# A change to a kernel

A Trainium2 kernel in raw Bass. Each change is traced through the code before it is run; then its result is given, and at the end why.

## The inputs

The reference program's inputs, by name, type and shape:

~~~text
x: float32 [2, 256, 512]
ctx_4096: float32 [2, 512, 512]
g_xattn: float32 [1]
g_ffn: float32 [1]
L0_xattn_x1_scale: float32 [1]
L0_xattn_x1_zp: float32 [1]
L0_xattn_x2_scale: float32 [1]
L0_xattn_x2_zp: float32 [1]
L0_ffn_w_gate: float32 [1376, 512]
L0_ffn_w_up: float32 [1376, 512]
L0_ffn_w_down: float32 [512, 1376]
~~~

## The kernel

This version passes the check below.

~~~python
from contextlib import ExitStack
import concourse.bass as bass
from concourse import mybir
F32 = mybir.dt.float32
BF16 = mybir.dt.bfloat16
F16 = mybir.dt.float16
I16 = mybir.dt.int16
ALU = mybir.AluOpType
ACT = mybir.ActivationFunctionType
AX_X = mybir.AxisListType.X
P = 128
F16_ZERO = 1536.0
ROUND = 1.5 * 2.0**23 + 0x6600
QMID = 128.0
LEVELS = 127.0
LN_EPS = 1e-5
CLIP = 1e-5
def gated_layer(nc, x, ctx, w_gate_t, w_up_t, w_down_t, params, out):
    B, S, H = x.shape
    K = ctx.shape[1]
    I = w_gate_t.shape[1]
    T = B * S // P
    TB = S // P
    C = H // P
    KC = K // P
    NB = -(-I // P)
    LAST = I - (NB - 1) * P
    IP = NB * P
    G = 3
    GW = -(-I // G)
    R = 5
    LOT = 4
    group = [(j * GW, min(I, (j + 1) * GW)) for j in range(G)]
    W_COUNT = float(I * H)
    assert K == H and H == 512 and LAST % 32 == 0 and TB == 2
    TURNS = [(0, 0), (0, 1), (0, 2), (1, 0), (1, 1), (0, 3), (1, 2), (1, 3)]
    WARM = [31, 16, 10, 6]
    out_part = [(t, 0, H) for t in range(T - 1)] + [(T - 1, 0, H // 2), (T - 1, H // 2, H)]
    down_part = [(0, 4), (4, 8), (8, NB)]
    with ExitStack() as stack:
        def sb(name, shape, dt):
            return stack.enter_context(nc.sbuf_tensor(name, shape, dt))
        def psum(name, shape, dt):
            return stack.enter_context(nc.psum_tensor(name, shape, dt))
        def sem(name):
            return stack.enter_context(nc.semaphore(name))
        prm = sb("prm", [P, 6], F32)
        gates = sb("gates", [P, 2], F32)
        inv_s = sb("inv_s", [P, 2], F32)
        mid_z = sb("mid_z", [P, 2], F32)
        neg_d = sb("neg_d", [P, 2], F32)
        c_attn = sb("c_attn", [P, 2], F32)
        c_mid = sb("c_mid", [P, 2], F32)
        c_kdd = sb("c_kdd", [P, 1], F32)
        tok_rest = sb("tok_rest", [P, T], F32)
        xs = sb("xs", [P, T, H], F32)
        xq32 = sb("xq32", [P, T, H], F32)
        xq16 = sb("xq16", [P, T, H], BF16)
        ctx32 = sb("ctx32", [P, B, KC, H], F32)
        ctxq = sb("ctxq", [P, B, KC, H], BF16)
        p1t = sb("p1t", [P, C, T * P], BF16)
        x2t = sb("x2t", [P, C, T * P], BF16)
        wg32 = sb("wg32", [P, C, I], F32)
        wu32 = sb("wu32", [P, C, I], F32)
        wd32 = sb("wd32", [P, NB, H], F32)
        wgq = sb("wgq", [P, C, I], BF16)
        wuq = sb("wuq", [P, C, I], BF16)
        wdq = sb("wdq", [P, NB, H], BF16)
        gated = sb("gated", [P, T, IP], F32)
        prod_t = sb("prod_t", [P, 2, NB, P], BF16)
        junk_c = sb("junk_c", [P, 1], F32)
        eps_c = sb("eps_c", [P, 1], F32)
        round_c = sb("round_c", [P, 1], F32)
        id_bf = sb("id_bf", [P, P], BF16)
        id_f16 = sb("id_f16", [P, P], F16)
        ones_bf = sb("ones_bf", [P, P], BF16)
        ones_32 = sb("ones_32", [P, P], F32)
        zeros = sb("zeros", [P, 512], BF16)
        stats = sb("stats", [P, 2, T, 6], F32)
        mv = sb("mv", [P, 2, T, 2], F32)
        ln = sb("ln", [P, 2, 8, T], F32)
        amax = sb("amax", [P, T], F32)
        isx = sb("isx", [P, T], F32)
        gated_f = sb("gated_f", [P, T], F32)
        gq = sb("gq", [P, 4, T], F32)
        c_out = sb("c_out", [P, T], F32)
        part = sb("part", [P, 3, C], F32)
        wmean = sb("wmean", [P, 3], F32)
        winv = sb("winv", [P, 3], F32)
        w_gu = sb("w_gu", [P, 1], F32)
        k_down = sb("k_down", [P, 1], F32)
        ring = [psum(f"ring{i}", [P, 512], F32) for i in range(R)]
        bank_t = [psum(f"bank_t{i}", [P, 1024], F16) for i in range(2)]
        bank_o = psum("bank_o", [P, 512], F32)
        col_bank = [bank_o, ring[T]]
        row_bank = ring[T - 1]
        def turned(t, dt):
            return bank_t[t % 2][:].bitcast(dt)[:, 0:C * P]
        prm_in = sem("prm_in")
        x_in = [sem(f"x_in{t}") for t in range(T)]
        ctx_in = [sem(f"ctx_in{i}") for i in range(2 * B)]
        w_in = [[sem(f"w{n}_in{i}") for i in range(C if n < 2 else len(down_part))] for n in range(3)]
        out_done = sem("out_done")
        consts_ready = sem("consts_ready")
        zeros_ready = sem("zeros_ready")
        pool_step = sem("pool_step")
        tanh_ready = sem("tanh_ready")
        prm_ready = sem("prm_ready")
        dve_step = sem("dve_step")
        var_ready = sem("var_ready")
        root_ready = sem("root_ready")
        norm1_ready = sem("norm1_ready")
        x_rounded = sem("x_rounded")
        x_rounded_act = sem("x_rounded_act")
        ctx_rounded_act = sem("ctx_rounded_act")
        ctx_rounded_pool = sem("ctx_rounded_pool")
        ctxq_ready = sem("ctxq_ready")
        xq_ready = sem("xq_ready")
        turned_ready = sem("turned_ready")
        p1t_ready = sem("p1t_ready")
        col_sums = sem("col_sums")
        row_sums = sem("row_sums")
        tok_rest_ready = sem("tok_rest_ready")
        rest_ready = sem("rest_ready")
        x_rest_dve = sem("x_rest_dve")
        x_rest_pool = sem("x_rest_pool")
        attn_ready = sem("attn_ready")
        x1_ready = sem("x1_ready")
        centred = sem("centred")
        x2_rounded = sem("x2_rounded")
        turned2_ready = sem("turned2_ready")
        x2t_ready = sem("x2t_ready")
        part_ready = sem("part_ready")
        total_ready = sem("total_ready")
        winv_ready = sem("winv_ready")
        w_rounded = [sem(f"w{n}_rounded") for n in range(2)]
        w_rounded_pool = [sem(f"w{n}_rounded_pool") for n in range(3)]
        w_rounded_act = sem("w_rounded_act")
        wq_ready = [sem(f"w{n}q_ready") for n in range(3)]
        gate_ready = sem("gate_ready")
        relu_ready = sem("relu_ready")
        square_ready = sem("square_ready")
        square_pool = sem("square_pool")
        up_ready = sem("up_ready")
        prod_ready = sem("prod_ready")
        pscale_ready = sem("pscale_ready")
        prod_rounded = sem("prod_rounded")
        prod_rounded_dve = sem("prod_rounded_dve")
        prod_turned = sem("prod_turned")
        prod_t_ready = [sem(f"prod_t_ready{h}") for h in range(2)]
        down_ready = sem("down_ready")
        out_ready = sem("out_ready")
        x_dram = x.rearrange("b (t p) h -> p (b t) h", p=P)
        out_dram = out.rearrange("b (t p) h -> p (b t) h", p=P)
        ctx_dram = ctx.rearrange("b (c p) n -> b p c n", p=P)
        gu_dram = [w.rearrange("(c p) i -> c p i", p=P) for w in (w_gate_t, w_up_t)]
        gu_32, gu_q = (wg32, wu32), (wgq, wuq)
        w_q16 = [w[:].bitcast(I16) for w in (wgq, wuq, wdq)]
        def piece(view, n, j):
            if n < 2:
                return view[:, :, group[j][0]:group[j][1]]
            return view[:, down_part[j][0]:down_part[j][1], :]
        def half_ctx(i):
            return i // 2, slice((i % 2) * KC // 2, (i % 2 + 1) * KC // 2)
        def blocks_of_lot(h):
            return (0, LOT) if h == 0 else (LOT, NB)
        round_on = [["dve", "pool", "act"], ["dve", "pool", "dve"], ["pool", "pool", "pool"]]
        sum_on = [["act"] * 4, ["act"] * 4, ["act"] * 3]
        def rounded_before(n, j):
            return round_on[n][:j + 1].count(round_on[n][j])
        def round_weights(eng, n, j):
            return eng.tensor_scalar(piece(w_q16[n], n, j), piece((wg32, wu32, wd32)[n], n, j),
                                     winv[:, n:n + 1], 0.0, ALU.mult, ALU.add)
        def summed(n, i):
            if n < 2:
                return gu_32[n][:, i, :], gu_q[n][:, i, :]
            lo, hi = down_part[i]
            return wd32[:, lo:hi, :], wdq[:, lo:hi, :]
        def weights_landed(eng, n, i):
            eng.wait_ge(w_in[n][i], 32 if (n, i) == (2, len(down_part) - 1) else 16)
        def turn_of(n, t, j):
            return TURNS.index((n, t)) * G + j
        def turn_of_down(t):
            return 2 * T * G + t - 1
        down_bank = [bank_o] + [ring[turn_of_down(t) % R] for t in range(1, T)]
        block = stack.enter_context(nc.Block())
        @block.sync
        def _(sp):
            for t in range(T):
                sp.dma_start(xs[:, t, :], x_dram[:, t, :]).then_inc(x_in[t], 16)
            for i in range(2 * B):
                b, rows = half_ctx(i)
                sp.dma_start(ctx32[:, b, rows, :], ctx_dram[b][:, rows, :]).then_inc(ctx_in[i], 16)
            for n in range(2):
                for c in range(C):
                    sp.dma_start(gu_32[n][:, c, :], gu_dram[n][c]).then_inc(w_in[n][c], 16)
            full = w_down_t[0:(NB - 1) * P].rearrange("(n p) h -> p n h", p=P)
            for i, (lo, hi) in enumerate(down_part):
                end = min(hi, NB - 1)
                sp.dma_start(wd32[:, lo:end, :], full[:, lo:end, :]).then_inc(w_in[2][i], 16)
            sp.dma_start(wd32[0:LAST, NB - 1, :], w_down_t[(NB - 1) * P:I, :]).then_inc(w_in[2][-1], 16)
            for i, (t, lo, hi) in enumerate(out_part):
                sp.wait_ge(out_ready, i + 1)
                sp.dma_start(out_dram[:, t, lo:hi], xs[:, t, lo:hi]).then_inc(out_done, 16)
            sp.wait_ge(out_done, 16 * len(out_part))
        @block.gpsimd
        def _(pool):
            g = nc.gpsimd
            g.memset(eps_c[:], LN_EPS)
            g.memset(round_c[:], ROUND)
            g.memset(part[:], 0.0)
            g.memset(ones_bf[:], 1.0)
            g.memset(id_bf[:], 0.0)
            g.memset(id_f16[:], 0.0)
            g.memset(ones_32[:], 1.0).then_inc(pool_step, 1)
            pool.wait_ge(pool_step, 1)
            for eye in (id_bf, id_f16):
                last = g.affine_select(out=eye[:], in_=eye[:], compare_op=ALU.not_equal, fill=1.0, base=0,
                                       pattern=[[-1, P]], channel_multiplier=1)
            last.then_inc(pool_step, 1)
            pool.wait_ge(pool_step, 2)
            g.memset(wd32[LAST:P, NB - 1, :], 0.0).then_inc(pool_step, 1)
            pool.wait_ge(pool_step, 3)
            for t in range(T):
                last = g.memset(gated[:, t, I:IP], ROUND)
            last.then_inc(consts_ready, 1)
            pool.wait_ge(prm_ready, 1)
            for i in (1, 3):
                b, rows = half_ctx(i)
                pool.wait_ge(ctx_in[i], 16)
                g.tensor_scalar(ctxq[:, b, rows, :].bitcast(I16), ctx32[:, b, rows, :], inv_s[:, 1:2],
                                neg_d[:, 1:2], ALU.mult, ALU.add).then_inc(ctx_rounded_pool, 1)
            for t in range(TB, T):
                pool.wait_ge(rest_ready, t + 1)
                g.tensor_tensor(xs[:, t, :], xs[:, t, :], xq32[:, t, :], ALU.add).then_inc(x_rest_pool, 1)
            for n in range(3):
                pool.wait_ge(winv_ready, n + 1)
                for j in range(len(round_on[n])):
                    if round_on[n][j] == "pool":
                        round_weights(g, n, j).then_inc(w_rounded_pool[n], 1)
            pool.wait_ge(relu_ready, T * G)
            g.tensor_tensor(gated[:, T - 1, 0:I], gated[:, T - 1, 0:I], gated[:, T - 1, 0:I],
                            ALU.mult).then_inc(square_pool, 1)
        @block.scalar
        def _(act):
            s = nc.scalar
            act.dma_start(prm[:], params.partition_broadcast(P)).then_inc(prm_in, 16)
            act.wait_ge(prm_in, 16)
            s.activation(gates[:], prm[:, 0:2], ACT.Tanh).then_inc(tanh_ready, 1)
            act.wait_ge(consts_ready, 1)
            s.activation(junk_c[:], eps_c[:], ACT.Sqrt)
            def sum_weights(n, i):
                weights_landed(act, n, i)
                src, dst = summed(n, i)
                s.activation(dst, src, ACT.Abs, accum_out=part[:, n, i:i + 1]).then_inc(part_ready, 1)
            def round_ctx(i):
                b, rows = half_ctx(i)
                act.wait_ge(ctx_in[i], 16)
                s.activation(ctxq[:, b, rows, :].bitcast(I16), ctx32[:, b, rows, :], ACT.Identity,
                             bias=neg_d[:, 1:2], scale=inv_s[:, 1:2]).then_inc(ctx_rounded_act, 1)
            def zero_point_rest(t):
                act.wait_ge(col_sums, t // TB + 1)
                act.wait_ge(tok_rest_ready, t // TB + 1)
                s.activation(xq32[:, t, :], col_bank[t // TB][:], ACT.Identity, bias=tok_rest[:, t:t + 1],
                             scale=c_mid[:, 0:1]).then_inc(rest_ready, 1)
            def centre(b):
                act.wait_ge(var_ready, b + 2)
                sl = slice(b * TB, (b + 1) * TB)
                s.activation(ln[:, 1, 1, sl], ln[:, 1, 0, sl], ACT.Sqrt).then_inc(root_ready, 1)
                for t in range(b * TB, (b + 1) * TB):
                    s.activation(xq32[:, t, :], xs[:, t, :], ACT.Identity,
                                 bias=ln[:, 1, 2, t:t + 1]).then_inc(centred, 1)
            def gate_relu(t):
                for j, (lo, hi) in enumerate(group):
                    act.wait_ge(gate_ready, t * G + j + 1)
                    s.activation(gated[:, t, lo:hi], ring[turn_of(0, t, j) % R][:, 0:hi - lo],
                                 ACT.Relu).then_inc(relu_ready, 1)
            def gate_square(t):
                act.wait_ge(relu_ready, (t + 1) * G)
                s.activation(gated[:, t, 0:I], gated[:, t, 0:I], ACT.Square).then_inc(square_ready, 1)
            def round_gate(j):
                act.wait_ge(winv_ready, 1)
                s.activation(piece(w_q16[0], 0, j), piece(wg32, 0, j), ACT.Copy,
                             scale=winv[:, 0:1]).then_inc(w_rounded_act, 1)
            def round_product(t):
                act.wait_ge(pscale_ready, t + 1)
                s.activation(gated[:, t, 0:I], gated[:, t, 0:I], ACT.Identity,
                             bias=round_c[:], scale=gq[:, 2, t:t + 1]).then_inc(prod_rounded, 1)
            def keep_product(t, h):
                act.wait_ge(prod_turned, 2 * t + h + 1)
                if h == 0 and t >= 2:
                    act.wait_ge(down_ready, t - 1)
                lo, hi = blocks_of_lot(h)
                s.activation(prod_t[:, t % 2, lo:hi, :],
                             bank_t[h][:, 0:(hi - lo) * P].rearrange("p (n q) -> p n q", q=P),
                             ACT.Copy, bias=-F16_ZERO).then_inc(prod_t_ready[h], 1)
            act.wait_ge(var_ready, 1)
            s.activation(ln[:, 0, 1, :], ln[:, 0, 0, :], ACT.Sqrt).then_inc(root_ready, 1)
            act.wait_ge(prm_ready, 1)
            round_ctx(0)
            act.wait_ge(norm1_ready, 1)
            for t in range(TB, T):
                s.activation(xq16[:, t, :].bitcast(I16), xs[:, t, :], ACT.Identity,
                             bias=ln[:, 0, 6, t:t + 1], scale=ln[:, 0, 5, t:t + 1]).then_inc(x_rounded_act, 1)
            round_ctx(2)
            zero_point_rest(0)
            zero_point_rest(1)
            sum_weights(0, 0)
            zero_point_rest(2)
            zero_point_rest(3)
            sum_weights(0, 1)
            centre(0)
            sum_weights(0, 2)
            sum_weights(0, 3)
            sum_weights(1, 0)
            sum_weights(1, 1)
            round_gate(2)
            centre(1)
            sum_weights(1, 2)
            sum_weights(1, 3)
            gate_relu(0)
            sum_weights(2, 0)
            gate_square(0)
            gate_relu(1)
            gate_relu(2)
            sum_weights(2, 1)
            sum_weights(2, 2)
            gate_square(1)
            gate_square(2)
            gate_relu(3)
            for t in range(T - 1):
                round_product(t)
                keep_product(t, 0)
                keep_product(t, 1)
            keep_product(T - 1, 0)
        @block.vector
        def _(dve):
            v = nc.vector
            steps = [0]
            def mark(ins):
                steps[0] += 1
                ins.then_inc(dve_step, 1)
                return steps[0]
            def link(ins):
                dve.wait_ge(dve_step, mark(ins))
            def stats_of(m, t):
                return mark(v.bn_stats(stats[:, m, t, :], xs[:, t, :]))
            v.memset(zeros[:], 0.0).then_inc(zeros_ready, 1)
            for t in range(TB):
                dve.wait_ge(x_in[t], 16)
                stats_of(0, t)
            dve.wait_ge(prm_in, 16)
            v.reciprocal(inv_s[:], prm[:, 2:4])
            v.tensor_scalar(neg_d[:], prm[:, 4:6], -QMID, None, ALU.add)
            mids = mark(v.tensor_scalar(mid_z[:], prm[:, 4:6], -1.0, QMID, ALU.mult, ALU.add))
            s1s2 = mark(v.tensor_scalar(c_attn[:, 0:1], prm[:, 2:3], prm[:, 3:4], None, ALU.mult))
            dve.wait_ge(dve_step, mids)
            v.tensor_scalar(c_kdd[:], mid_z[:, 0:1], mid_z[:, 1:2], float(K), ALU.mult,
                            ALU.mult).then_inc(prm_ready, 1)
            dve.wait_ge(tanh_ready, 1)
            dve.wait_ge(dve_step, s1s2)
            c_done = mark(v.tensor_tensor(c_attn[:, 1:2], c_attn[:, 0:1], gates[:, 0:1], ALU.mult))
            for t in range(TB, T):
                dve.wait_ge(x_in[t], 16)
                last = stats_of(0, t)
            dve.wait_ge(dve_step, c_done)
            v.tensor_scalar(c_mid[:], mid_z[:], c_attn[:, 1:2], None, ALU.mult)
            v.tensor_tensor(c_kdd[:], c_kdd[:], c_attn[:, 1:2], ALU.mult)
            dve.wait_ge(dve_step, last)
            for t in range(T):
                last = v.bn_aggr(mv[:, 0, t, :], stats[:, 0, t, :])
            link(last)
            def newton(m, sl, between=()):
                w = ln[:, m, :, sl]
                between = list(between)
                def step(ins):
                    n = mark(ins)
                    if between:
                        between.pop(0)()
                    dve.wait_ge(dve_step, n)
                step(v.reciprocal(w[:, 1], w[:, 1]))
                step(v.tensor_tensor(w[:, 3], w[:, 0], w[:, 1], ALU.mult))
                step(v.tensor_tensor(w[:, 3], w[:, 3], w[:, 1], ALU.mult))
                step(v.tensor_scalar(w[:, 3], w[:, 3], -0.5, 1.5, ALU.mult, ALU.add))
                step(v.tensor_tensor(w[:, 3], w[:, 3], w[:, 1], ALU.mult))
            every = slice(0, T)
            v.tensor_scalar(ln[:, 0, 0, :], mv[:, 0, :, 1], LN_EPS, None, ALU.add).then_inc(var_ready, 1)
            dve.wait_ge(root_ready, 1)
            newton(0, every)
            link(v.tensor_scalar(ln[:, 0, 5, :], ln[:, 0, 3, :], inv_s[:, 0:1], None, ALU.mult))
            link(v.tensor_tensor(ln[:, 0, 4, :], ln[:, 0, 5, :], mv[:, 0, :, 0], ALU.mult))
            v.tensor_scalar(ln[:, 0, 6, :], ln[:, 0, 4, :], -1.0, neg_d[:, 0:1], ALU.mult,
                            ALU.add).then_inc(norm1_ready, 1)
            dve.wait_ge(norm1_ready, 1)
            def round_x(t):
                v.tensor_scalar(xq16[:, t, :].bitcast(I16), xs[:, t, :], ln[:, 0, 5, t:t + 1],
                                ln[:, 0, 6, t:t + 1], ALU.mult, ALU.add).then_inc(x_rounded, 1)
            def clip_x(t):
                if t < TB:
                    dve.wait_ge(x_rounded, t + 1)
                else:
                    dve.wait_ge(x_rounded_act, t - TB + 1)
                v.tensor_scalar(xq16[:, t, :], xq16[:, t, :].bitcast(I16), -QMID, QMID - 1.0, ALU.max,
                                ALU.min).then_inc(xq_ready, 1)
            def clip_ctx(i):
                b, rows = half_ctx(i)
                dve.wait_ge((ctx_rounded_act, ctx_rounded_pool)[i % 2], i // 2 + 1)
                v.tensor_scalar(ctxq[:, b, rows, :], ctxq[:, b, rows, :].bitcast(I16), -QMID, QMID - 1.0,
                                ALU.max, ALU.min).then_inc(ctxq_ready, 1)
            def keep_p1t(t):
                dve.wait_ge(turned_ready, t + 1)
                v.tensor_copy(p1t[:, :, t * P:(t + 1) * P],
                              turned(t, BF16).rearrange("p (c q) -> p c q", q=P)).then_inc(p1t_ready, 1)
            def token_rest(b):
                dve.wait_ge(row_sums, b + 1)
                sl = slice(b * TB, (b + 1) * TB)
                v.tensor_scalar(tok_rest[:, sl], row_bank[:, sl], c_mid[:, 1:2], c_kdd[:], ALU.mult,
                                ALU.add).then_inc(tok_rest_ready, 1)
            def add_rest(t):
                dve.wait_ge(rest_ready, t + 1)
                v.tensor_tensor(xs[:, t, :], xs[:, t, :], xq32[:, t, :], ALU.add).then_inc(x_rest_dve, 1)
            def first_residual(t):
                dve.wait_ge(attn_ready, t + 1)
                if t < TB:
                    dve.wait_ge(x_rest_dve, t + 1)
                else:
                    dve.wait_ge(x_rest_pool, t - TB + 1)
                v.scalar_tensor_tensor(out=xs[:, t, :], in0=ring[t][:], scalar=c_attn[:, 1:2],
                                       in1=xs[:, t, :], op0=ALU.mult, op1=ALU.add).then_inc(x1_ready, 1)
            def x1_stats(t):
                dve.wait_ge(x1_ready, t + 1)
                return stats_of(1, t)
            def x1_moments(b, stats_done):
                sl = slice(b * TB, (b + 1) * TB)
                dve.wait_ge(dve_step, stats_done)
                for t in range(b * TB, (b + 1) * TB):
                    last = v.bn_aggr(mv[:, 1, t, :], stats[:, 1, t, :])
                link(last)
                v.tensor_scalar(ln[:, 1, 2, sl], mv[:, 1, sl, 0], -1.0, None, ALU.mult)
                v.tensor_scalar(ln[:, 1, 0, sl], mv[:, 1, sl, 1], LN_EPS, None, ALU.add).then_inc(var_ready, 1)
            def x1_amax(t):
                dve.wait_ge(centred, t + 1)
                return mark(v.tensor_reduce(amax[:, t:t + 1], xq32[:, t, :], AX_X, ALU.max,
                                            apply_absolute_value=True))
            def x1_scales(b, between=()):
                sl = slice(b * TB, (b + 1) * TB)
                w = ln[:, 1, :, sl]
                between = list(between)
                def step(ins):
                    n = mark(ins)
                    if between:
                        between.pop(0)()
                    dve.wait_ge(dve_step, n)
                step(v.tensor_tensor(w[:, 4], amax[:, sl], w[:, 3], ALU.mult))
                step(v.tensor_scalar(w[:, 4], w[:, 4], CLIP, None, ALU.max))
                step(v.reciprocal(w[:, 5], w[:, 4]))
                step(v.scalar_tensor_tensor(out=w[:, 6], in0=w[:, 5], scalar=LEVELS, in1=w[:, 3],
                                            op0=ALU.mult, op1=ALU.mult))
                v.tensor_scalar(isx[:, sl], w[:, 4], 1.0 / LEVELS, None, ALU.mult)
                for t in range(b * TB, (b + 1) * TB):
                    v.tensor_scalar(xq32[:, t, :], xq32[:, t, :], ln[:, 1, 6, t:t + 1], ROUND, ALU.mult,
                                    ALU.add).then_inc(x2_rounded, 1)
            def keep_x2t(t):
                dve.wait_ge(turned2_ready, t + 1)
                v.tensor_scalar(x2t[:, :, t * P:(t + 1) * P],
                                turned(t, F16).rearrange("p (c q) -> p c q", q=P), -F16_ZERO, None,
                                ALU.add).then_inc(x2t_ready, 1)
            def sum_weights(n, i):
                weights_landed(dve, n, i)
                v.tensor_reduce(part[:, n, i:i + 1], summed(n, i)[0],
                                AX_X, ALU.add, apply_absolute_value=True).then_inc(part_ready, 1)
            def weight_scale(n):
                dve.wait_ge(total_ready, n + 1)
                one = slice(n, n + 1)
                link(v.reduce_sum(wmean[:, one], bank_o[:, n * C:(n + 1) * C], AX_X))
                link(v.tensor_scalar(wmean[:, one], wmean[:, one], 1.0 / W_COUNT, CLIP, ALU.mult, ALU.max))
                v.reciprocal(winv[:, one], wmean[:, one]).then_inc(winv_ready, 1)
            def round_piece(n, j):
                dve.wait_ge(winv_ready, n + 1)
                round_weights(v, n, j).then_inc(w_rounded[n], 1)
            def clip_piece(n, j):
                if round_on[n][j] == "act":
                    dve.wait_ge(w_rounded_act, rounded_before(n, j))
                else:
                    dve.wait_ge((w_rounded_pool if round_on[n][j] == "pool" else w_rounded)[n], rounded_before(n, j))
                v.tensor_scalar(piece((wgq, wuq, wdq)[n], n, j), piece(w_q16[n], n, j), -1.0, 1.0, ALU.max,
                                ALU.min).then_inc(wq_ready[n], 1)
            for t in range(TB):
                round_x(t)
            for t in range(TB):
                clip_x(t)
            clip_ctx(0)
            for t in range(TB):
                keep_p1t(t)
            clip_ctx(1)
            for t in range(TB, T):
                clip_x(t)
            token_rest(0)
            for t in range(TB, T):
                keep_p1t(t)
            clip_ctx(2)
            clip_ctx(3)
            for t in range(TB):
                add_rest(t)
            token_rest(1)
            for t in range(TB):
                first_residual(t)
            for t in range(TB):
                last = x1_stats(t)
            x1_moments(0, last)
            first_residual(2)
            dve.wait_ge(root_ready, 2)
            last = []
            newton(1, slice(0, TB), [lambda: first_residual(3), lambda: last.append(x1_stats(2)),
                                     lambda: x1_amax(0), lambda: last.append(x1_amax(1))])
            dve.wait_ge(dve_step, last[1])
            x1_scales(0, [lambda: last.append(x1_stats(3)), lambda: weight_scale(0)])
            x1_moments(1, last[2])
            for t in range(TB):
                keep_x2t(t)
            round_piece(0, 0)
            clip_piece(0, 0)
            clip_piece(0, 1)
            dve.wait_ge(root_ready, 3)
            newton(1, slice(TB, T), [lambda: clip_piece(0, 2), lambda: x1_amax(2),
                                     lambda: last.append(x1_amax(3))])
            dve.wait_ge(dve_step, last[3])
            x1_scales(1)
            weight_scale(1)
            units = [mark(v.tensor_tensor(gated_f[:], isx[:], isx[:], ALU.mult))]
            dve.wait_ge(winv_ready, 2)
            units.append(mark(v.tensor_scalar(w_gu[:], wmean[:, 0:1], wmean[:, 0:1], wmean[:, 1:2], ALU.mult,
                                              ALU.mult)))
            round_piece(1, 0)
            for t in range(TB, T):
                keep_x2t(t)
            dve.wait_ge(dve_step, units[-1])
            units.append(mark(v.scalar_tensor_tensor(out=gated_f[:], in0=gated_f[:], scalar=w_gu[:], in1=isx[:],
                                                     op0=ALU.mult, op1=ALU.mult)))
            clip_piece(1, 0)
            clip_piece(1, 1)
            round_piece(1, 2)
            clip_piece(1, 2)
            dve.wait_ge(dve_step, units[-1])
            def gated_product(t, j):
                lo, hi = group[j]
                dve.wait_ge(up_ready, t * G + j + 1)
                if j == 0:
                    if t < T - 1:
                        dve.wait_ge(square_ready, t + 1)
                    else:
                        dve.wait_ge(square_pool, 1)
                v.tensor_tensor(gated[:, t, lo:hi], ring[turn_of(1, t, j) % R][:, 0:hi - lo],
                                gated[:, t, lo:hi], ALU.mult).then_inc(prod_ready, 1)
            def product_amax(t):
                dve.wait_ge(prod_ready, (t + 1) * G)
                return mark(v.tensor_reduce(gq[:, 0, t:t + 1], gated[:, t, 0:I], AX_X, ALU.max,
                                            apply_absolute_value=True))
            def product_scale(t, between):
                one = slice(t, t + 1)
                n = product_amax(t)
                between[0]()
                dve.wait_ge(dve_step, n)
                n = mark(v.tensor_scalar(gq[:, 0, one], gq[:, 0, one], gated_f[:, one], CLIP, ALU.mult, ALU.max))
                between[1]()
                dve.wait_ge(dve_step, n)
                n = mark(v.reciprocal(gq[:, 1, one], gq[:, 0, one]))
                between[2]()
                dve.wait_ge(dve_step, n)
                v.tensor_scalar(gq[:, 2, one], gq[:, 1, one], gated_f[:, one], LEVELS, ALU.mult,
                                ALU.mult).then_inc(pscale_ready, 1)
            def down_factor(t):
                return mark(v.tensor_scalar(c_out[:, t:t + 1], gq[:, 0, t:t + 1], k_down[:, 0:1], None, ALU.mult))
            def second_residual(i):
                t, lo, hi = out_part[i]
                dve.wait_ge(down_ready, t + 1)
                v.scalar_tensor_tensor(out=xs[:, t, lo:hi], in0=down_bank[t][:, lo:hi], scalar=c_out[:, t:t + 1],
                                       in1=xs[:, t, lo:hi], op0=ALU.mult, op1=ALU.add).then_inc(out_ready, 1)
            for j in range(G):
                gated_product(0, j)
            product_scale(0, [lambda: weight_scale(2), lambda: gated_product(1, 0), lambda: gated_product(1, 1)])
            gated_product(1, 2)
            dve.wait_ge(winv_ready, 3)
            k_done = mark(v.tensor_scalar(k_down[:], wmean[:, 2:3], gates[:, 1:2], 1.0 / LEVELS, ALU.mult,
                                          ALU.mult))
            clip_piece(2, 0)
            product_scale(1, [lambda: gated_product(2, 0), lambda: gated_product(2, 1), lambda: gated_product(2, 2)])
            clip_piece(2, 1)
            clip_piece(2, 2)
            product_scale(2, [lambda: gated_product(3, 0), lambda: gated_product(3, 1), lambda: gated_product(3, 2)])
            dve.wait_ge(dve_step, k_done)
            product_scale(3, [lambda: down_factor(0), lambda: down_factor(1), lambda: down_factor(2)])
            dve.wait_ge(pscale_ready, T)
            v.tensor_scalar(gated[:, T - 1, 0:I], gated[:, T - 1, 0:I], gq[:, 2, T - 1:T],
                            ROUND, ALU.mult, ALU.add).then_inc(prod_rounded_dve, 1)
            last = down_factor(3)
            second_residual(0)
            dve.wait_ge(prod_turned, 2 * T)
            dve.wait_ge(down_ready, T - 2)
            v.tensor_scalar(prod_t[:, (T - 1) % 2, LOT:NB, :],
                            bank_t[1][:, 0:(NB - LOT) * P].rearrange("p (n q) -> p n q", q=P),
                            -F16_ZERO, None, ALU.add).then_inc(prod_t_ready[1], 1)
            second_residual(1)
            dve.wait_ge(dve_step, last)
            for i in range(2, len(out_part)):
                second_residual(i)
        @block.tensor
        def _(pe):
            m = nc.tensor
            first_block = [lo for lo, _ in down_part]
            def turn_x(t):
                pe.wait_ge(xq_ready, t + 1)
                if t >= 2:
                    pe.wait_ge(p1t_ready, t - 1)
                o = turned(t, BF16)
                for c in range(C):
                    last = m.transpose(o[:, c * P:(c + 1) * P], xq16[:, t, c * P:(c + 1) * P], id_bf[:])
                last.then_inc(turned_ready, 1)
            def turn_x1(t):
                pe.wait_ge(x2_rounded, t + 1)
                if t >= 2:
                    pe.wait_ge(x2t_ready, t - 1)
                o = turned(t, F16)
                low = xq32[:, t, :].bitcast(F16).rearrange("p (h two) -> p h two", two=2)
                for c in range(C):
                    last = m.transpose(o[:, c * P:(c + 1) * P], low[:, c * P:(c + 1) * P, 0], id_f16[:])
                last.then_inc(turned2_ready, 1)
            def sum_columns(b):
                for c in range(KC):
                    if c % 2 == 0:
                        pe.wait_ge(ctxq_ready, 2 * b + c // 2 + 1)
                    last = m.matmul(col_bank[b][:], ones_bf[:], ctxq[:, b, c, :], start=(c == 0),
                                    stop=(c == KC - 1))
                last.then_inc(col_sums, 1)
            def sum_rows(b):
                for t in range(b * TB, (b + 1) * TB):
                    pe.wait_ge(p1t_ready, t + 1)
                    for c in range(C):
                        last = m.matmul(row_bank[:, t:t + 1], p1t[:, c, t * P:(t + 1) * P],
                                        ones_bf[:, 0:1], start=(c == 0), stop=(c == C - 1))
                last.then_inc(row_sums, 1)
            def attend(t):
                pe.wait_ge(p1t_ready, t + 1)
                if ring[t] is row_bank:
                    pe.wait_ge(tok_rest_ready, B)
                for c in range(KC):
                    last = m.matmul(ring[t][:], p1t[:, c, t * P:(t + 1) * P], ctxq[:, t // TB, c, :],
                                    start=(c == 0), stop=(c == KC - 1))
                last.then_inc(attn_ready, 1)
            def weight_total(n):
                pe.wait_ge(part_ready, (C, 2 * C, 2 * C + len(down_part))[n])
                m.matmul(bank_o[:, n * C:(n + 1) * C], ones_32[:], part[:, n, :], start=True,
                         stop=True).then_inc(total_ready, 1)
            def project(n, t):
                if n == 0:
                    pe.wait_ge(x2t_ready, t + 1)
                for j, (lo, hi) in enumerate(group):
                    turn = turn_of(n, t, j)
                    if turn < R:
                        pe.wait_ge(x1_ready, min(turn + 1, T))
                    else:
                        n0, t0 = TURNS[(turn - R) // G]
                        pe.wait_ge((relu_ready, prod_ready)[n0], t0 * G + (turn - R) % G + 1)
                    if t == 0:
                        pe.wait_ge(wq_ready[n], j + 1)
                    for c in range(C):
                        last = m.matmul(ring[turn % R][:, 0:hi - lo], x2t[:, c, t * P:(t + 1) * P],
                                        gu_q[n][:, c, lo:hi], start=(c == 0), stop=(c == C - 1))
                    last.then_inc((gate_ready, up_ready)[n], 1)
            def turn_product(t):
                if t < T - 1:
                    pe.wait_ge(prod_rounded, t + 1)
                else:
                    pe.wait_ge(prod_rounded_dve, 1)
                low = gated[:, t, :].bitcast(F16).rearrange("p (i two) -> p i two", two=2)
                for h in range(2):
                    if t >= 1:
                        pe.wait_ge(prod_t_ready[h], t)
                    lo, hi = blocks_of_lot(h)
                    for i in range(lo, hi):
                        last = m.transpose(bank_t[h][:, (i - lo) * P:(i - lo + 1) * P],
                                           low[:, i * P:(i + 1) * P, 0], id_f16[:])
                    last.then_inc(prod_turned, 1)
            def down(t, h):
                if t >= 1 and h == 0:
                    n0, t0 = TURNS[(turn_of_down(t) - R) // G]
                    pe.wait_ge((relu_ready, prod_ready)[n0], t0 * G + (turn_of_down(t) - R) % G + 1)
                pe.wait_ge(prod_t_ready[h], t + 1)
                lo, hi = blocks_of_lot(h)
                for i in range(lo, hi):
                    if t == 0 and i in first_block:
                        pe.wait_ge(wq_ready[2], first_block.index(i) + 1)
                    last = m.matmul(down_bank[t][:], prod_t[:, t % 2, i, :], wdq[:, i, :], start=(i == 0),
                                    stop=(i == NB - 1))
                if h == 1:
                    last.then_inc(down_ready, 1)
            def keep_warm(bank, n):
                for _ in range(n):
                    m.matmul(bank[:], zeros[:, 0:P], zeros[:], start=True, stop=True)
            pe.wait_ge(zeros_ready, 1)
            keep_warm(ring[0], WARM[0])
            pe.wait_ge(consts_ready, 1)
            for t in range(TB):
                turn_x(t)
            sum_rows(0)
            for t in range(TB, T):
                turn_x(t)
            sum_columns(0)
            attend(0)
            attend(1)
            sum_rows(1)
            sum_columns(1)
            attend(2)
            attend(3)
            pe.wait_ge(rest_ready, T)
            keep_warm(ring[T], WARM[1])
            weight_total(0)
            keep_warm(ring[T], WARM[2])
            for t in range(TB):
                turn_x1(t)
            keep_warm(ring[T], WARM[3])
            project(0, 0)
            weight_total(1)
            project(0, 1)
            for t in range(TB, T):
                turn_x1(t)
            project(0, 2)
            project(1, 0)
            project(1, 1)
            weight_total(2)
            project(0, 3)
            project(1, 2)
            turn_product(0)
            project(1, 3)
            down(0, 0)
            turn_product(1)
            down(0, 1)
            down(1, 0)
            down(1, 1)
            turn_product(2)
            down(2, 0)
            turn_product(3)
            down(2, 1)
            down(3, 0)
            down(3, 1)
def kernel(x, ctx_4096, g_xattn, g_ffn, L0_xattn_x1_scale, L0_xattn_x1_zp, L0_xattn_x2_scale,
           L0_xattn_x2_zp, L0_ffn_w_gate, L0_ffn_w_up, L0_ffn_w_down):
    import numpy as np
    import concourse.bacc as bacc
    from concourse.bass_utils import run_bass_kernel_spmd
    scalars = [g_xattn, g_ffn, L0_xattn_x1_scale, L0_xattn_x2_scale, L0_xattn_x1_zp, L0_xattn_x2_zp]
    arrays = {
        "x": np.ascontiguousarray(x),
        "ctx": np.ascontiguousarray(ctx_4096),
        "w_gate_t": np.ascontiguousarray(np.asarray(L0_ffn_w_gate).T),
        "w_up_t": np.ascontiguousarray(np.asarray(L0_ffn_w_up).T),
        "w_down_t": np.ascontiguousarray(np.asarray(L0_ffn_w_down).T),
        "params": np.concatenate([np.asarray(a).reshape(1) for a in scalars]),
    }
    nc = bacc.Bacc("TRN2", target_bir_lowering=False, num_devices=1)
    args = [nc.dram_tensor(name, a.shape, mybir.dt.from_np(a.dtype), kind="ExternalInput").ap()
            for name, a in arrays.items()]
    out = nc.dram_tensor("out", arrays["x"].shape, F32, kind="ExternalOutput").ap()
    gated_layer(nc, *args, out)
    return run_bass_kernel_spmd(nc, [arrays], core_ids=[0]).results[0]["out"]
~~~

## The check

Each version is built for the chip and then run in the instruction-level simulator with its race detector on. The run must end, and the outputs must be finite and agree with the reference within bounds. A version can fail by a data race, a semaphore race, a deadlock, NaN or inf, wrong values, a read of memory that it has not written, or a refusal by the build. The simulator fills memory that was never written with NaN and refuses most reads of bytes that still belong to an earlier tile. The race detector takes semaphore waits and drains, with what follows from them, as order. Queue order serves between TensorE's matmuls and transposes, except in the row-tile case below; on another engine it does not order a compute instruction's write after an earlier compute instruction's read, whatever the distance. It also counts as data races, when nothing orders them, two engines on one PSUM bank and 32-partition quadrant, reads included; two matmuls from different row tiles of one tiling mode into one bank and quadrant; and two Pool instructions in which different Q7 cores both read or both write the same 16 partitions, the cores being counted from each operand's start partition. A wait on an engine's compute instruction covers its earlier compute instructions. Most reads of SBUF or PSUM bytes last written under another tensor's name are refused, padding included.

## Change 1, to the kernel above

~~~diff
--- before.py
+++ after.py
@@ -470,11 +470,19 @@
                 v.tensor_reduce(part[:, n, i:i + 1], summed(n, i)[0],
                                 AX_X, ALU.add, apply_absolute_value=True).then_inc(part_ready, 1)
             def weight_scale(n):
-                dve.wait_ge(total_ready, n + 1)
                 one = slice(n, n + 1)
-                link(v.reduce_sum(wmean[:, one], bank_o[:, n * C:(n + 1) * C], AX_X))
-                link(v.tensor_scalar(wmean[:, one], wmean[:, one], 1.0 / W_COUNT, CLIP, ALU.mult, ALU.max))
-                v.reciprocal(winv[:, one], wmean[:, one]).then_inc(winv_ready, 1)
+                done = []
+                def add_parts():
+                    dve.wait_ge(total_ready, n + 1)
+                    done.append(mark(v.reduce_sum(wmean[:, one], bank_o[:, n * C:(n + 1) * C], AX_X)))
+                def mean():
+                    dve.wait_ge(dve_step, done[0])
+                    done.append(mark(v.tensor_scalar(wmean[:, one], wmean[:, one], 1.0 / W_COUNT, CLIP, ALU.mult,
+                                                     ALU.max)))
+                def inverse():
+                    dve.wait_ge(dve_step, done[1])
+                    v.reciprocal(winv[:, one], wmean[:, one]).then_inc(winv_ready, 1)
+                return [add_parts, mean, inverse]
             def round_piece(n, j):
                 dve.wait_ge(winv_ready, n + 1)
                 round_weights(v, n, j).then_inc(w_rounded[n], 1)
@@ -514,19 +522,17 @@
             newton(1, slice(0, TB), [lambda: first_residual(3), lambda: last.append(x1_stats(2)),
                                      lambda: x1_amax(0), lambda: last.append(x1_amax(1))])
             dve.wait_ge(dve_step, last[1])
-            x1_scales(0, [lambda: last.append(x1_stats(3)), lambda: weight_scale(0)])
+            x1_scales(0, [lambda: last.append(x1_stats(3))] + weight_scale(0))
             x1_moments(1, last[2])
             for t in range(TB):
                 keep_x2t(t)
             round_piece(0, 0)
             clip_piece(0, 0)
-            clip_piece(0, 1)
             dve.wait_ge(root_ready, 3)
-            newton(1, slice(TB, T), [lambda: clip_piece(0, 2), lambda: x1_amax(2),
+            newton(1, slice(TB, T), [lambda: clip_piece(0, 1), lambda: clip_piece(0, 2), lambda: x1_amax(2),
                                      lambda: last.append(x1_amax(3))])
             dve.wait_ge(dve_step, last[3])
-            x1_scales(1)
-            weight_scale(1)
+            x1_scales(1, weight_scale(1))
             units = [mark(v.tensor_tensor(gated_f[:], isx[:], isx[:], ALU.mult))]
             dve.wait_ge(winv_ready, 2)
             units.append(mark(v.tensor_scalar(w_gu[:], wmean[:, 0:1], wmean[:, 0:1], wmean[:, 1:2], ALU.mult,
@@ -578,7 +584,10 @@
                                        in1=xs[:, t, lo:hi], op0=ALU.mult, op1=ALU.add).then_inc(out_ready, 1)
             for j in range(G):
                 gated_product(0, j)
-            product_scale(0, [lambda: weight_scale(2), lambda: gated_product(1, 0), lambda: gated_product(1, 1)])
+            down_scale = weight_scale(2)
+            product_scale(0, [lambda: (gated_product(1, 0), down_scale[0]()),
+                              lambda: (gated_product(1, 1), down_scale[1]()),
+                              lambda: down_scale[2]()])
             gated_product(1, 2)
             dve.wait_ge(winv_ready, 3)
             k_done = mark(v.tensor_scalar(k_down[:], wmean[:, 2:3], gates[:, 1:2], 1.0 / LEVELS, ALU.mult,
~~~

### Trace

1. The diff, in order.
- `weight_scale(n)` now returns three closures, `add_parts`, `mean` and `inverse`. They touch `bank_o`, `wmean`, `winv`, `total_ready`, `dve_step` and `winv_ready`.
- `x1_scales(0, ...)` gets four fillers: `x1_stats(3)` and the three closures for n=0.
- `clip_piece(0, 1)` moves into the second `newton`, which now has four fillers.
- `x1_scales(1)` followed by `weight_scale(1)` becomes `x1_scales(1, weight_scale(1))`.
- `product_scale(0, ...)` interleaves `weight_scale(2)` with `gated_product(1, 0)` and `(1, 1)`.

2. Are all the closures called, and do their step numbers hold? `x1_scales` has four `step` calls, each popping one filler.
- For b=0, let the first step mark n. `x1_stats(3)` is n+1, step 2 is n+2 and `add_parts` is n+3.
- Step 3 is n+4. `mean` waits for n+3 and marks n+5.
- Step 4 is n+6. `inverse` waits for n+5 and increments `winv_ready` to 1.
- All four are popped, and each read of `wmean` follows a wait on its writer.

For b=1 three fillers meet four steps. In the second `newton` four fillers meet five steps. Nothing is left uncalled.

3. Do the indices into `last` still match? The first `newton` appends `x1_stats(2)` as [0] and `x1_amax(1)` as [1]. `x1_scales(0)` appends `x1_stats(3)` as [2], which `x1_moments(1, last[2])` uses. The second `newton` appends `x1_amax(3)` as [3], the value waited on before `x1_scales(1)`. The indices agree.

4. Can the n=0 wait block for ever? `total_ready` 1 needs `part_ready` 4 from ScalarE's `sum_weights(0, 0..3)`. The last two follow `centre(0)`, which needs `var_ready` 2 from `x1_moments(0, last)`, issued earlier. On TensorE `weight_total(0)` stands before `turn_x1`, so it does not need `x2_rounded`. The wait is satisfiable.

5. Can the n=1 wait block, now that it sits before the `x2_rounded` increments of b=1? `weight_total(1)` follows `project(0, 0)`, which needs `x2t_ready` 1 and `wq_ready[0]` up to 3. `keep_x2t(0)` and all three `clip_piece(0, j)` precede `x1_scales(1)`. `clip_piece(0, 2)` needs `round_gate(2)`, which needs only `winv_ready` 1 and stands before `centre(1)` on ScalarE. `part_ready` 8 needs `sum_weights(1, 2)` and `(1, 3)` after `centre(1)`, whose `var_ready` 3 comes from `x1_moments(1, ...)`, also earlier. The `turn_x1` calls for t=2 and 3 come after `weight_total(1)` in the TensorE queue. No cycle forms.

6. Can the n=2 reordering block? `gated_product(1, 0)` now precedes the `total_ready` 3 wait. It needs `up_ready` 4 and `square_ready` 2.
- `project(1, 1)` takes turns 12 to 14. Their ring waits are `relu_ready` 8, `relu_ready` 9 and `prod_ready` 1, the last from `gated_product(0, 0)`.
- `gate_square(1)` depends on relu results and on ScalarE's preceding weight sums, not on VectorE's pending work.
- `weight_total(2)` follows `project(1, 1)` and needs `part_ready` 11, given by `sum_weights(2, 2)` before `gate_square(1)`.

`gated_product(1, 1)` needs `up_ready` 5, also from `project(1, 1)`. This part proceeds.

7. Does `bank_o` collide? `weight_total(1)` comes after `project(0, 0)` waited for `wq_ready[0]`. That clip chain depends on `winv_ready` 1, which follows the first `reduce_sum`. Likewise `project(1, 0)` waits for `wq_ready[1]`, behind `winv_ready` 2, before `weight_total(2)`. `down(0, 0)` waits for `wq_ready[2]`, behind `winv_ready` 3. PSUM reads and writes are ordered.

8. The moved block carried waits of its own. What did the old `weight_scale(1)` order after `x1_scales(1)`? It ran `link(v.reduce_sum(...))` and a second `link`, each waiting on `dve_step`. Since a wait on an engine's compute instruction covers its earlier compute instructions, those links also covered the unmarked tail of `x1_scales(1)`:
`v.tensor_scalar(isx[:, sl], w[:, 4], 1.0 / LEVELS, None, ALU.mult)`.

9. The new VectorE order at that place, with b=1 and `sl` = 2:4:
- step 4 writes `w[:, 6]`; `inverse` issues the reciprocal into `winv`; then the wait for step 4;
- `isx[:, 2:4]` is written with no increment;
- two `tensor_scalar` writes into `xq32[:, 2, :]` and `xq32[:, 3, :]` increment `x2_rounded`;
- `units = [mark(v.tensor_tensor(gated_f[:], isx[:], isx[:], ALU.mult))]` reads `isx[:, 0:4]`.

Is there a wait between the write of `isx[:, 2:4]` and that read? The last one before it is the `dve_step` wait that ends step 4, and it precedes the write. `dve.wait_ge(winv_ready, 2)` comes after the read, and its increment comes from `inverse`, before the `isx` write. VectorE never waits on `x2_rounded` here. No semaphore orders the write and the read.

10. Does issue order on VectorE close it? The Trainium skill, in the VectorE perf modes page, says the pipeline drain does not make a same-engine read-after-write safe. It also reports that one intervening VectorE op removed the stale read in its measurement, and two stand here. So silicon may well return good values. The check, however, counts semaphore waits and drains as order and grants queue order to TensorE only; the two rounding ops are neither. Columns 0:2 of `isx` are covered by many later waits, so the exposed bytes are columns 2 and 3.

11. Do the other dismantled links leave gaps? After `x1_scales(0)`, `x1_moments(1, last[2])` waits and links again before anything reads `isx`. In `product_scale(0)`, `gated_f` was covered by the `units[-1]` wait, and `k_down` reads `wmean` after `winv_ready` 3. The second read of `isx`, in the later `scalar_tensor_tensor`, follows a wait on `units[-1]`, which is later in the queue than the `isx` write. The read in step 9 is the only one exposed.

12. Weighing: no deadlock, lost closure, bank conflict or illegal operand was found. The unordered write and read of `isx[:, 2:4]` on VectorE is there on every schedule, because the instructions are fixed in program order with no wait between them. The forecast is a data race reported on `isx`, at the first `gated_f` product.

Verdict before the run: it fails with a data race (chance of passing: 4 in 100).

### Result

The version failed with a data race.

~~~text
RaceCondition: Single-core race (core 0)
READ(isx) without proper synchronization with prior op WRITE(isx) which is DVE instruction #98, but this READ is only synchronized with DVE instructions through #97.
Prior Instruction I-427 : DVE TensorScalarPtr wait:S[dve_step]>=47 out=[dt.float32@isx_set+2:[[4, 128], [1, 2]]] in=[dt.float32@ln_set+50:[[64, 128], [1, 2]], 0.007874015748031496] op0=AluOpType.mult reverse0=False op1=AluOpType.bypass reverse1=False apply_transpose=False is_tensor_scalar_addr=False is_scalar_tensor_tensor=False is_tensor_tensor_scan=False negate_second_output=False 
Current Instruction I-430 : DVE TensorTensor out=[dt.float32@gated_f_set:[[4, 128], [1, 4]]] in=[dt.float32@isx_set:[[4, 128], [1, 4]], dt.float32@isx_set:[[4, 128], [1, 4]]] op=AluOpType.mult  update:S[dve_step]++1
Prior Instruction Traceback:
  File 
~~~

## Trying a fix

Step 9 found this fault. I-427 writes `isx[:, 2:4]` (`isx_set+2`); its own wait, `dve_step` 47, precedes that write. I-430 is the `gated_f` product reading all four columns. A wait after the write is needed; `x2_rounded` at T covers it through the later roundings.

~~~diff
--- before.py
+++ after.py
@@ -534,4 +534,5 @@
             dve.wait_ge(dve_step, last[3])
             x1_scales(1, weight_scale(1))
+            dve.wait_ge(x2_rounded, T)
             units = [mark(v.tensor_tensor(gated_f[:], isx[:], isx[:], ALU.mult))]
             dve.wait_ge(winv_ready, 2)
~~~

`x1_scales` increments `x2_rounded` twice per call, so the two calls reach T = 4, and the last increment is behind both writes of `isx`. All four increments are issued before the new wait, so it cannot block, and none comes later. The interleaved closures stay as they are. The `w_gu` and second `isx` reads already have waits. The remaining risk is a race elsewhere that the first report hid; the recount found none. Chance of passing: 95 in 100.

The patched version passed the check.

The run confirms that a wait on `x2_rounded` at T, between the `isx` write and the `gated_f` product, satisfies the check; the patched version was not run on a chip. It cures the fault and keeps all the interleaving. The product now also waits for both `xq32` roundings, which the data do not require. Marking the `isx` write and waiting on that `dve_step` count would order it more narrowly; that was not tried.

## Why change 1 failed

The check takes only semaphore waits and drains as order between two VectorE instructions. In the kernel that passed, the two `link` calls of `weight_scale(1)` stood between write and read and waited on later marks.

On a chip the VectorE page of the Trainium skill says program order alone is not safe, but one intervening VectorE instruction removed the stale reads it measured. Two stand here, so harm is unlikely; not run.

The trace in hindsight. The forecast was right, by the right cause. Steps 8 and 9 decided it.

Step 9 is false in one place: "step 4 writes `w[:, 6]`; `inverse` issues the reciprocal into `winv`; then the wait for step 4". With b=1 there are three fillers, so `inverse` is popped after step 3, the reciprocal of `w[:, 4]`, and before step 4 is issued. The finding is unaffected.

The patched version passed with one added wait, so no second fault was hidden behind the first in this check.

To carry over. When a helper with waits is split up and threaded into earlier steps, list every write and read, marked or not, that its waits used to cover, and find the wait or drain that now covers each of them before every later access that conflicts with it, on the same queue (TensorE's apart, except in the row-tile case) as well as on another engine's.
